# A change to a kernel

A Trainium2 kernel in raw Bass. Each change is traced through the code before it is run; then its result is given, and at the end why.

## The inputs

From the reference program:

~~~python
kernel_name = 'mk_adaln_d2_jaxref_r4_fc2bb1'
~~~

The reference program's inputs, by name, type and shape:

~~~text
L0_attn_x: float32 [4, 1024, 256]
L0_attn_wq_w: float32 [256, 256]
L0_attn_wq_b: float32 [256]
L0_attn_wk_w: float32 [256, 256]
L0_attn_wk_b: float32 [256]
L0_attn_wv_w: float32 [256, 256]
L0_attn_wv_b: float32 [256]
L0_attn_wo_w: float32 [256, 256]
L0_attn_wo_b: float32 [256]
L0_attn_qn_w: float32 [16]
L0_attn_kn_w: float32 [16]
L0_ffn_gate_v: float32 [8, 256]
L0_ffn_gate_g: float32 [8]
L0_ffn_gate_b: float32 [8]
L0_ffn_w1_v: float32 [8, 1024, 256]
L0_ffn_w1_g: float32 [8, 1024]
L0_ffn_b1: float32 [8, 1024]
L0_ffn_w2_v: float32 [8, 256, 1024]
L0_ffn_w2_g: float32 [8, 256]
L0_ffn_b2: float32 [8, 256]
L0_c: float32 [4, 256]
L0_wmod: float32 [256, 1536]
L1_attn_Wqkv: float32 [256, 768]
L1_attn_bqkv: float32 [768]
L1_attn_Wproj: float32 [256, 256]
L1_attn_bproj: float32 [256]
L1_ffn_ln_g: float32 [256]
L1_ffn_ln_b: float32 [256]
L1_ffn_rW: float32 [256, 8]
L1_ffn_rb: float32 [8]
L1_ffn_W1: float32 [8, 256, 512]
L1_ffn_b1: float32 [8, 512]
L1_ffn_W2: float32 [8, 512, 256]
L1_ffn_b2: float32 [8, 256]
L1_c: float32 [4, 256]
L1_wmod: float32 [256, 1536]
~~~

## The kernel

This version passes the check below. Parts that the changes do not touch are left out, as marked.

~~~python
from contextlib import ExitStack
import numpy as np
import concourse.bass as bass
from concourse import mybir
ACT = mybir.ActivationFunctionType
ALU = mybir.AluOpType
AX = mybir.AxisListType
F32 = mybir.dt.float32
BF16 = mybir.dt.bfloat16
F16 = mybir.dt.float16
U32 = mybir.dt.uint32
I32 = mybir.dt.int32
P = 128
B, L, D = 4, 1024, 256
N_TOK = B * L
TILES = N_TOK // P
TPB = L // P
DC = D // P
HEADS, HD = 16, 16
# ... lines 20 to 22 left out
EXPERTS = 8
ROWS = 256
XT = 2 * N_TOK // ROWS + EXPERTS
EPS = 1e-5
NEG = -1e30
SLOTS = 6
KROWS = SLOTS * HD
KAUG = KROWS + 3
QK = 4
HALF = 512
HT = HALF // P
def constants():
# ... lines 35 to 48 left out
    ang = (np.arange(L, dtype=np.float32)[None, :] * inv[(r % HD) // 2][:, None]).astype(np.float32)
# ... lines 50 to 52 left out
class Program:
# ... lines 54 to 56 left out
    def sb(self, ctx, name, shape, dt=F32):
        return ctx.enter_context(self.nc.sbuf_tensor(name, shape, dt))
    def ps(self, ctx, name, shape, dt=F32):
        return ctx.enter_context(self.nc.psum_tensor(name, shape, dt))
    def sem(self, ctx, name):
        handle = ctx.enter_context(self.nc.semaphore(name))
        ctx.callback(lambda: self.nc.gpsimd.sem_clear(handle))
        return handle
# ... lines 65 to 80 left out
    def resident(self, ctx):
        self.x = self.sb(ctx, "x_res", [P, TILES, D])
        self.ident = self.sb(ctx, "ident", [P, P])
# ... lines 84 to 87 left out
        self.mod_col = self.sb(ctx, "mod_col", [P, 2, 12, B])
# ... lines 89 to 91 left out
        self.mod_d = nc.dram_tensor("mod_d", (P, 2, 4, B, D), F32, kind="Internal").ap()
        self.parts_d = nc.dram_tensor("parts_d", (2, 3, QK * P, N_TOK), BF16, kind="Internal").ap()
        self.v_d = nc.dram_tensor("v_d", (2, N_TOK, 2 * D), F32, kind="Internal").ap()
    def setup(self):
        nc, d = self.nc, self.dram
        with ExitStack() as ctx:
            cT = self.sb(ctx, "cT", [P, 2, DC, B])
            sT = self.sb(ctx, "sT", [P, 2, DC, B])
            sgm = self.sb(ctx, "sgm", [P, 2, DC, B])
            sbc = self.sb(ctx, "sbc", [P, 2, DC, B, P])
# ... lines 102 to 104 left out
            mod_row = self.sb(ctx, "mod_row", [P, 2, 4, B, D])
# ... lines 106 to 121 left out
            with nc.Block() as block:
                @block.sync
                def _(sp):
# ... lines 125 to 129 left out
                    sp.dma_start(self.ident[:, :], d["c_ident"]).then_inc(const_in, 16)
# ... lines 131 to 138 left out
                def _(pool):
                    pool.memset(ones[:, :], 1.0).then_inc(ones_set, 1)
                    pool.wait_ge(const_in, 48)
                    pool.tensor_copy(self.ident_bf[:, :], self.ident[:, :]).then_inc(cast, 1)
                    pool.tensor_copy(self.ident_h[:, :], self.ident[:, :]).then_inc(cast, 1)
# ... lines 144 to 150 left out
                def _(dve):
                    dve.wait_ge(sig, 1)
                    nc.vector.tensor_tensor(sT[:, :, :, :], cT[:, :, :, :], sgm[:, :, :, :], ALU.mult).then_inc(silu, 1)
                    dve.wait_ge(silu, 1)
                    dve.wait_ge(ones_set, 1)
                    for l in range(2):
                        for c in range(DC):
                            for b in range(B):
                                nc.vector.tensor_scalar(sbc[:, l, c, b, :], ones[:, :], sT[:, l, c, b:b + 1], None, ALU.mult).then_inc(spread, 1)
                    for l in range(2):
                        dve.wait_ge(col_mm, l + 1)
                        cols = pcol[:, l, 0:12 * B].rearrange("p (m b) -> p m b", b=B)
                        nc.vector.tensor_copy(self.mod_col[:, l, :, :], cols).then_inc(mod_ch, 1)
                        dve.wait_ge(mod_ch, 2 * l + 1)
                        ca = self.mod_col[:, l, :, :].rearrange("p (g six) b -> p g six b", six=6)[:, :, 2:4, :]
                        nc.vector.tensor_scalar(ca, ca, 1.0, None, ALU.add).then_inc(mod_ch, 1)
                    n = 0
                    for l in range(2):
                        for kind in range(4):
                            for bp in range(B // 2):
# ... lines 171 to 173 left out
                                if kind >= 2:
                                    nc.vector.tensor_scalar(dst, src, float(kind - 2), None, ALU.add).then_inc(row_ev, 1)
                                else:
                                    dve.wait_ge(row_ev, n)
                                    m = 4 + 3 * (l * 4 + kind * 2 + bp)
                                    nc.vector.tensor_scalar(gtmp[:, :, :], src, 0.0, 2.0, ALU.is_ge, ALU.mult).then_inc(mod_ch, 1)
                                    dve.wait_ge(mod_ch, m + 1)
                                    nc.vector.tensor_scalar(gtmp[:, :, :], gtmp[:, :, :], -1.0, None, ALU.add).then_inc(mod_ch, 1)
                                    dve.wait_ge(mod_ch, m + 2)
                                    nc.vector.tensor_tensor(dst, gtmp[:, :, :], src, ALU.mult).then_inc(mod_ch, 1)
                                    dve.wait_ge(mod_ch, m + 3)
                                    nc.vector.scalar_tensor_tensor(out=dst, in0=dst, scalar=0.25, in1=gtmp[:, :, :], op0=ALU.max, op1=ALU.mult).then_inc(row_ev, 1)
                                n += 1
                @block.tensor
                def _(pe):
                    pe.wait_ge(silu, 1)
                    for l in range(2):
                        for m in range(12):
                            for c in range(DC):
                                mm = nc.tensor.matmul(pcol[:, l, m * B:(m + 1) * B], wmod[:, l, c, m * P:(m + 1) * P], sT[:, l, c, :],
                                                      start=(c == 0), stop=(c == DC - 1))
                        mm.then_inc(col_mm, 1)
                    pe.wait_ge(spread, 2 * DC * B)
                    n = 0
                    for l in range(2):
                        for kind, at in enumerate((2, 5, 3, 4)):
                            for bp in range(B // 2):
                                if n >= 4:
                                    pe.wait_ge(row_ev, n - 3)
                                for bb in range(2):
                                    for c in range(DC):
                                        mm = nc.tensor.matmul(prow[:, n % 4, bb * D:(bb + 1) * D], sbc[:, l, c, 2 * bp + bb, :],
                                                              wmod[:, l, c, at * D:(at + 1) * D], start=(c == 0), stop=(c == DC - 1))
                                mm.then_inc(row_mm, 1)
                                n += 1
    def project(self, layer):
        nc, d = self.nc, self.dram
        rope = layer == 1
        with ExitStack() as ctx:
# ... lines 213 to 253 stand in the diff
                    with nc.allow_non_contiguous_dma(reason="bias and norm columns"):
                        if rope:
                            sp.dma_start(w[:, :, :], d["L1_attn_Wqkv"].rearrange("(c p) n -> p c n", p=P)).then_inc(w_in, 16)
                            sp.dma_start(bias[:, :], d["L1_attn_bqkv"][0:2 * D].rearrange("(c p) -> p c", p=P)).then_inc(w_in, 16)
                            sp.dma_start(bv[:, :], d["L1_attn_bqkv"][2 * D:3 * D].partition_broadcast(P)).then_inc(w_in, 16)
                            sp.dma_start(cs[:, :, :], d["c_rope"]).then_inc(w_in, 16)
                            sp.dma_start(aux[:, :], d["c_swap"]).then_inc(w_in, 16)
                        else:
                            for j, n in enumerate("qkv"):
                                sp.dma_start(w[:, :, j * D:(j + 1) * D], d[f"L0_attn_w{n}_wT"].rearrange("(c p) n -> p c n", p=P)).then_inc(w_in, 16)
                            for j, n in enumerate("qk"):
                                sp.dma_start(bias[:, 2 * j:2 * j + 2], d[f"L0_attn_w{n}_b"].rearrange("(c p) -> p c", p=P)).then_inc(w_in, 16)
                            sp.dma_start(bv[:, :], d["L0_attn_wv_b"].partition_broadcast(P)).then_inc(w_in, 16)
# ... lines 267 to 414 stand in the diff
            if layer == 0:
                ks = list(range(max(0, i - 1), i + 1))
                for h0 in range(0, HG, 4 // len(ks)):
                    out.append((i, range(h0, h0 + 4 // len(ks)), ks, 0))
            else:
                n = i + 1
                per = 4 if n == 1 else 2 if n == 2 else 1
                for h0 in range(0, HG, per):
                    out.append((i, range(h0, h0 + per), list(range(0, min(n, 4))), 0))
                    if n > 4:
                        out.append((i, range(h0, h0 + per), list(range(4, n)), 1))
        return out
    def exp_units(self, layer):
        out = []
        for c in range(2):
            unit = []
            for j in range(TPB):
                lo, hi = j, (TPB if layer else j + 2)
                lo, hi = max(lo, 4 * c), min(hi, 4 * c + 4)
                if lo < hi:
                    unit.append((j, (lo - 4 * c) * P, (hi - 4 * c) * P))
            out.append(unit)
        return out
    def attend(self, layer):
        nc = self.nc
        with ExitStack() as ctx:
            T = f"a{layer}_"
            SETS = 4
            sb = lambda n, s, t=F32: self.sb(ctx, T + n, s, t)
            sem = lambda n: self.sem(ctx, T + n)
            Ks = [sb(f"Ks{i}", [KAUG, HG, L], BF16) for i in range(SETS)]
            Qs = [sb(f"Qs{i}", [KAUG, HG, L], BF16) for i in range(SETS)]
            V4 = [sb(f"V4{i}", [P, TPB, HG, 2 * HD]) for i in range(SETS)]
            NP = 4
            probs = sb("probs", [P, NP, 2, HALF])
            mx = sb("mx", [P, 2, HG, TPB])
            nm = sb("nm", [P, HG * TPB])
            nmr = sb("nmr", [HG * TPB, P])
            nmp = sb("nmp", [HG * TPB, 3, P], BF16)
            oT = sb("oT", [P, HALF])
# ... lines 455 to 475 left out
            def load(sp, par, b, hg):
                pd = self.parts_d[layer]
                row = lambda base: bass.ds(hg * (HG * HD) + base, HG * HD)
                for dst, base, slots in ((Qs[par], 0, SLOT_Q), (Ks[par], D, SLOT_K)):
                    for s, part in enumerate(slots):
                        src = pd[part, row(base), bass.ds(b * L, L)].rearrange("(g e) n -> e g n", e=HD)
                        sp.dma_start(dst[s * HD:(s + 1) * HD, :, :], src).then_inc(kq_in[par], 16)
                vsrc = self.v_d[layer][bass.ds(b * L, L), bass.ds(hg * (HG * 2 * HD), HG * 2 * HD)].rearrange("(t p) n -> p t n", p=P)
# ... lines 484 to 488 left out
            def pe_max(pe, par, s, u):
                i, hs, ks, part = maxu[u]
# ... lines 491 to 493 left out
                for n, h in enumerate(hs):
                    o = n * cols
                    diag = i in ks
                    mm = nc.tensor.matmul(pmx[:, u % 2, o:o + cols], Qs[par][0:KROWS, h, i * P:(i + 1) * P],
                                          Ks[par][0:KROWS, h, ks[0] * P:ks[0] * P + cols], start=True, stop=not diag, skip_group_check=True)
                    if diag and layer:
                        mm = nc.tensor.matmul(pmx[:, u % 2, o + cols - P:o + cols], self.ident_bf[:, :], mask[:, 0, :], start=False, stop=True, skip_group_check=True)
                    elif diag:
                        mm = nc.tensor.matmul(pmx[:, u % 2, o:o + cols], self.ident_bf[:, :], mask[:, 0, 2 * P - cols:2 * P], start=False, stop=True, skip_group_check=True)
                mm.then_inc(s_done, 1)
            def pe_nmT(pe, s):
                pe.wait_ge(nm_ready, s + 1)
                nc.tensor.transpose(pms[0:HG * TPB, 0:P], nm[:, :], self.ident[:, :]).then_inc(nmT_done, 1)
            def pe_st(pe, par, s, u):
# ... lines 508 to 510 left out
                for hh in range(2):
                    h = 2 * pr + hh
                    out = pst[:, 2 * (u % 2) + hh, :]
                    g0, g1 = c * HALF + q0, c * HALF + q1
                    diag = j * P - c * HALF if layer else q0
                    masked = (0 <= diag) if layer else True
                    mm = nc.tensor.matmul(out[:, q0:q1], Ks[par][:, h, j * P:(j + 1) * P], Qs[par][:, h, g0:g1], start=True, stop=not masked, skip_group_check=True)
                    if masked and layer:
                        mm = nc.tensor.matmul(out[:, diag:diag + P], self.ident_bf[:, :], mask[:, 1, :], start=False, stop=True, skip_group_check=True)
                    elif masked:
                        m0 = g0 - j * P
                        mm = nc.tensor.matmul(out[:, q0:q1], self.ident_bf[:, :], mask[:, 1, m0:m0 + q1 - q0], start=False, stop=True, skip_group_check=True)
                mm.then_inc(st_done, 1)
            def pe_pv(pe, par, s, v):
# ... lines 525 to 528 left out
                for h in range(HG):
                    mm = nc.tensor.matmul(pacc[32 * h:32 * h + 32, q0:q1], V4[par][:, j, h, :], probs[:, (2 * v + h // 2) % NP, h % 2, q0:q1],
                                          start=(k == 0), stop=(k == len(halves[c]) - 1), skip_group_check=True)
                mm.then_inc(pv_done, 1)
            def pe_oT(pe, s, c):
                pe.wait_ge(acc_out, 2 * s + c + 1)
                for t in range(4):
                    tr = nc.tensor.transpose(pms[:, t * P:(t + 1) * P], oT[:, t * P:(t + 1) * P], self.ident[:, :])
                tr.then_inc(oT_done, 1)
            seq = []
            for v in range(NV):
                seq += [("st", 2 * v), ("st", 2 * v + 1)]
                if v:
                    seq.append(("pv", v - 1))
                if v == len(halves[0]) + 1:
                    seq.append(("oT", 0))
            seq.append(("pv", NV - 1))
# ... lines 546 to 556 left out
            def pe_body(pe, par, s, maxes):
                for kind, a in plan:
                    if kind == "st":
                        pe_st(pe, par, s, a)
                    elif kind == "pv":
                        pe_pv(pe, par, s, a)
                    elif kind == "oT":
# ... lines 564 to 567 left out
                    elif maxes and kind == "max":
                        pe_max(pe, (par + 1) % SETS, s + 1, a)
                    elif maxes and kind == "nmT":
                        pe.wait_ge(norm_done, 2 * s + 2)
                        pe_nmT(pe, s + 1)
            def dve_max(dve, s, u):
                i, hs, ks, part = maxu[u]
# ... lines 575 to 577 left out
                nc.vector.tensor_reduce(mx[:, part, hs[0]:hs[0] + len(hs), i], src, AX.X, ALU.max).then_inc(m_done, 1)
# ... lines 579 to 678 left out
    def out_project(self, layer):
        nc, d = self.nc, self.dram
        with ExitStack() as ctx:
# ... lines 682 to 686 left out
            at = sb("at", [P, 2, D])
# ... lines 688 to 690 left out
            ptr = self.ps(ctx, T + "ptr", [P, 2, 512])
            py = self.ps(ctx, T + "py", [P, 2, 512])
            w_in, copied, tr_done, aT_ready, y_done, y_ch, x_done = (sem(n) for n in ("w_in", "copied", "tr_done", "aT_ready", "y_done", "y_ch", "x_done"))
            wname, bname = ("L0_attn_wo_wT", "L0_attn_wo_b") if layer == 0 else ("L1_attn_Wproj", "L1_attn_bproj")
            with nc.Block() as block:
# ... lines 696 to 709 left out
                def _(pe):
                    pe.wait_ge(w_in, 48)
                    with pe.Fori(0, TILES // 2) as r:
                        for par in range(2):
                            t = 2 * r + par
                            pe.wait_ge(copied, t + 1)
                            for c in range(DC):
                                tr = nc.tensor.transpose(ptr[:, par, c * P:(c + 1) * P], at[:, par, c * P:(c + 1) * P], self.ident[:, :])
# ... lines 718 to 720 left out
                            for c in range(DC):
                                mm = nc.tensor.matmul(py[:, par, 0:D], aT[:, par, c, :], wo[:, c, :], start=(c == 0), stop=(c == DC - 1))
                            mm.then_inc(y_done, 1)
                @block.vector
                def _(dve):
                    dve.wait_ge(w_in, 48)
                    dve.sem_inc(x_done, 2)
                    with dve.Fori(0, B) as b:
                        with dve.Fori(0, TPB // 2) as r:
                            for par in range(2):
# ... lines 731 to 737 left out
                                xt = self.x[:, bass.ds(t, 1), :].rearrange("p a d -> p (a d)")
                                nc.vector.tensor_tensor(xt, xt, y[:, par, :], ALU.add).then_inc(x_done, 1)
    def moe(self, layer):
        nc = self.nc
        with ExitStack() as ctx:
# ... lines 743 to 746 left out
            NH = self.NH
# ... lines 748 to 754 left out
            self.slot = self.sb(ctx, T + "slot", [P, 2, TILES], U32)
# ... lines 756 to 768 left out
    def moe_weights(self, layer):
# ... lines 770 to 773 left out
        with ExitStack() as ctx:
# ... lines 775 to 778 left out
            sq = sb("sq", [P, 2048])
# ... lines 780 to 789 left out
            sq1, ss1, sq2, ss2, root, w2_scaled, hi1, lo1, hi2, lo2, ch, gsq, gss, groot, zeroed = (
# ... lines 791 to 793 left out
            with nc.Block() as block:
# ... lines 795 to 845 left out
                def _(pe):
# ... lines 847 to 850 left out
                    for c in range(DC):
                        mm = nc.tensor.matmul(pgs[:, 0:EXPERTS], ones[:, :], sq[:, c * EXPERTS:(c + 1) * EXPERTS], start=(c == 0), stop=(c == DC - 1))
# ... lines 853 to 910 left out
            stats = sb("stats", [P, HT, nc.vector.BN_STATS_DIM])
            mv = sb("mv", [P, HT, 2])
            sd = sb("sd", [P, HT])
            rstd = sb("rstd", [P, HT])
            eps = sb("eps", [P, 1])
# ... lines 916 to 919 left out
            ptr = self.ps(ctx, T + "ptr", [P, 2, 512])
# ... lines 921 to 923 left out
            stats_seen = sem("stats_seen")
# ... lines 925 to 1034 left out
            at = sb("at", [P, TILES])
# ... lines 1036 to 1146 left out
    def moe_tiles(self, layer):
# ... lines 1148 to 1150 left out
        with ExitStack() as ctx:
# ... lines 1152 to 1161 left out
            py = self.ps(ctx, T + "py", [P, 2, 512])
# ... lines 1163 to 1166 left out
            G = NH // 2
# ... lines 1168 to 1343 left out
~~~

## The check

Each version is built for the chip and then run in the instruction-level simulator with its race detector on. The run must end, and the outputs must be finite and agree with the reference within bounds. A version can fail by a data race, a semaphore race, a deadlock, NaN or inf, wrong values, a read of memory that it has not written, or a refusal by the build. The simulator fills memory that was never written with NaN and refuses most reads of bytes that still belong to an earlier tile.

## Change 1, to the kernel above

~~~diff
--- before.py
+++ after.py
@@ -213,41 +213,65 @@
             T = f"p{layer}_"
             sb = lambda n, s, t=F32: self.sb(ctx, T + n, s, t)
             sem = lambda n: self.sem(ctx, T + n)
+            HEADS_CH = P // HD
             w = sb("w", [P, DC, 3 * D])
             bias = sb("bias", [P, QK])
             nw = sb("nw", [P, 2])
             bv = sb("bv", [P, D])
             aux = sb("aux", [P, P])
             cs = sb("cs", [P, 2, L]) if rope else None
-            stats = sb("stats", [P, HT, nc.vector.BN_STATS_DIM])
-            mv = sb("mv", [P, HT, 2])
-            sd = sb("sd", [P, HT])
-            rstd = sb("rstd", [P, HT])
+            stats = sb("stats", [P, 2, nc.vector.BN_STATS_DIM])
+            mv = sb("mv", [P, 4, 2])
+            sd = sb("sd", [P, 4])
+            rstd = sb("rstd", [P, 4])
             eps = sb("eps", [P, 1])
             modb = sb("modb", [P, 2, DC])
-            xn = sb("xn", [P, 2, HT, D])
+            xn = sb("xn", [P, 4, D])
             hT = sb("hT", [P, 2, DC, HALF])
-            u = sb("u", [P, 2, HALF])
-            sq = sb("sq", [P, 2, HALF])
-            rn = sb("rn", [P, 2, HALF])
-            un = sb("un", [P, 2, HALF])
+            raw = sb("raw", [P, 2, HALF]) if not rope else None
+            u = sb("u", [P, 4, HALF])
+            side = sb("side", [P, 2, HALF])
+            rn = sb("rn", [P, 2, HALF]) if rope else sb("rn", [P, 4, HT * HEADS_CH])
+            wide = sb("wide", [P, HALF]) if not rope else None
+            un = sb("un", [P, 4, HALF])
             rem = sb("rem", [P, 2, HALF])
-            part = sb("part", [P, 2, QK, 3, HALF], BF16)
+            part = sb("part", [P, 4, 3, HALF], BF16)
             vt = sb("vt", [P, 2, HT, HEADS, 2 * HD])
             ptr = self.ps(ctx, T + "ptr", [P, 2, 512])
             pqk = self.ps(ctx, T + "pqk", [P, 2, 512])
             pax = self.ps(ctx, T + "pax", [P, 2, 512])
             pv = self.ps(ctx, T + "pv", [P, 2, 512])
-            w_in, vt_set, sd_ready, rstd_ready, rn_ready = (sem(n) for n in ("w_in", "vt_set", "sd_ready", "rstd_ready", "rn_ready"))
-            ln, modc = sem("ln"), sem("modc")
-            xn_ready, tr_done, h_ready, qk_done, v_done = (sem(n) for n in ("xn_ready", "tr_done", "h_ready", "qk_done", "v_done"))
-            u_ready, sq_ready, aux_done, post, un_ready = (sem(n) for n in ("u_ready", "sq_ready", "aux_done", "post", "un_ready"))
-            hi_ready, rem_ready, mid_ready, lo_ready, v_ready = (sem(n) for n in ("hi_ready", "rem_ready", "mid_ready", "lo_ready", "v_ready"))
-            part_out = [sem("part_out0"), sem("part_out1")]
+            w_in, vt_set = sem("w_in"), sem("vt_set")
+            stats_ready, stats_seen, mv_ready, sd_ready, rstd_ready = (sem(n) for n in ("stats_ready", "stats_seen", "mv_ready", "sd_ready", "rstd_ready"))
+            xn_ready, tr_done, mod_ready, h_ready, qk_done, v_done, v_ready = (sem(n) for n in ("xn_ready", "tr_done", "mod_ready", "h_ready", "qk_done", "v_done", "v_ready"))
+            raw_ready, u_ready, side_ready, aux_done, mean_ready, rn_ready = (sem(n) for n in ("raw_ready", "u_ready", "side_ready", "aux_done", "mean_ready", "rn_ready"))
+            rms_ready, wide_ready, spread_done = sem("rms_ready"), sem("wide_ready"), sem("spread_done")
+            un_ready, hi_ready, rem_ready, mid_ready, lo_ready = (sem(n) for n in ("un_ready", "hi_ready", "rem_ready", "mid_ready", "lo_ready"))
+            part_out = [sem(f"part_out{i}") for i in range(4)]
             v_out = [sem("v_out0"), sem("v_out1")]
-            stats_seen = sem("stats_seen")
-            weights = 16 * (9 if not rope else 5)
-            POST = 2 if rope else 3
+            constants_in = 16 * (9 if not rope else 5)
+            UNITS = 2 * QK
+            AHEAD = 6
+            HIGH = 3 if rope else 5
+            LAST = HIGH + 2
+            def unit(b, k, behind):
+                q = k - behind
+                if q < 0:
+                    b, q = b - 1, q + UNITS
+                elif q >= UNITS:
+                    b, q = b + 1, q - UNITS
+                if isinstance(b, int) and not 0 <= b < B:
+                    return None
+                return b, q
+            def run(eng, slot):
+                for k in range(-AHEAD, UNITS):
+                    slot(0, k)
+                with eng.Fori(1, B - 1) as b:
+                    for k in range(UNITS):
+                        slot(b, k)
+                for k in range(UNITS + LAST + 1):
+                    slot(B - 1, k)
+            used = lambda count: not isinstance(count, int) or count > 0
             with nc.Block() as block:
                 @block.sync
                 def _(sp):
@@ -267,148 +291,230 @@
                             sp.dma_start(nw[:, 0:1], d["qn_rep"].rearrange("(p a) -> p a", a=1)).then_inc(w_in, 16)
                             sp.dma_start(nw[:, 1:2], d["kn_rep"].rearrange("(p a) -> p a", a=1)).then_inc(w_in, 16)
                             sp.dma_start(aux[:, :], d["c_heads"]).then_inc(w_in, 16)
-                    for half in range(2):
-                        sp.sem_inc(v_out[half], 16)
-                        sp.sem_inc(part_out[half], 16)
                     pd = self.parts_d[layer].rearrange("s (c p) n -> p c s n", p=P)
                     vd = self.v_d[layer].rearrange("(t p) n -> p t n", p=P)
                     with sp.Fori(0, B) as b:
-                        for half in range(2):
-                            n = 2 * b + half
-                            sp.wait_ge(v_ready, HT * n + HT)
-                            sp.dma_start(vd[:, bass.ds(n * HT, HT), :], vt[:, half, :, :, :].rearrange("p t h e -> p t (h e)")).then_inc(v_out[half], 16)
-                            sp.wait_ge(lo_ready, QK * n + QK)
-                            for ch in range(QK):
-                                sp.dma_start(pd[:, ch, :, bass.ds(n * HALF, HALF)], part[:, half, ch, :, :]).then_inc(part_out[half], 16)
+                        for q in range(UNITS):
+                            n, half = UNITS * b + q, q // QK
+                            sp.wait_ge(lo_ready, n + 1)
+                            sp.dma_start(pd[:, q % QK, :, bass.ds((2 * b + half) * HALF, HALF)], part[:, q % 4, :, :]).then_inc(part_out[q % 4], 16)
+                            if q % QK == QK - 1:
+                                sp.wait_ge(v_ready, n + 1)
+                                sp.dma_start(vd[:, bass.ds((2 * b + half) * HT, HT), :], vt[:, half, :, :, :].rearrange("p t h e -> p t (h e)")).then_inc(v_out[half], 16)
                     for half in range(2):
-                        sp.wait_ge(v_out[half], 16 * B + 16)
-                        sp.wait_ge(part_out[half], 16 * QK * B + 16)
+                        sp.wait_ge(v_out[half], 16 * B)
+                    for i in range(4):
+                        sp.wait_ge(part_out[i], 16 * 2 * B)
                 @block.gpsimd
                 def _(pool):
                     pool.memset(vt[:, :, :, :, HD + 1:2 * HD], 0.0).then_inc(vt_set, 1)
                     pool.memset(vt[:, :, :, :, HD:HD + 1], 1.0).then_inc(vt_set, 1)
                     pool.memset(eps[:, :], EPS).then_inc(vt_set, 1)
+                    pool.wait_ge(w_in, constants_in)
+                    def slot(b, k):
+                        if not rope and (at := unit(b, k, 1)):
+                            n, q = UNITS * at[0] + at[1], at[1]
+                            pool.wait_ge(u_ready, n + 1)
+                            if used(n - 1):
+                                pool.wait_ge(aux_done, n - 1)
+                            nc.gpsimd.tensor_tensor(side[:, q % 2, :], u[:, q % 4, :], u[:, q % 4, :], ALU.mult).then_inc(side_ready, 1)
+                        if rope and (at := unit(b, k, 1)):
+                            n, q = UNITS * at[0] + at[1], at[1]
+                            half = q // QK
+                            pool.wait_ge(u_ready, n + 1)
+                            if used(n - 1):
+                                pool.wait_ge(un_ready, n - 1)
+                            nc.gpsimd.tensor_tensor(side[:, q % 2, :], u[:, q % 4, :], cs[:, 0, half * HALF:(half + 1) * HALF], ALU.mult).then_inc(side_ready, 1)
+                        if at := unit(b, k, LAST):
+                            n, q = UNITS * at[0] + at[1], at[1]
+                            pool.wait_ge(mid_ready, n + 1)
+                            nc.gpsimd.tensor_tensor(part[:, q % 4, 2, :], rem[:, q % 2, :], part[:, q % 4, 1, :], ALU.subtract).then_inc(lo_ready, 1)
+                    run(pool, slot)
                 @block.vector
                 def _(dve):
-                    dve.wait_ge(w_in, weights)
+                    dve.wait_ge(w_in, constants_in)
                     dve.wait_ge(vt_set, 2)
-                    with dve.Fori(0, B) as b:
-                        for half in range(2):
-                            n = 2 * b + half
-                            xt = lambda t: self.x[:, bass.ds(TPB * b + HT * half + t, 1), :].rearrange("p a d -> p (a d)")
-                            K = 2 * HT
-                            for t in range(HT):
-                                nc.vector.bn_stats(stats[:, t, :], xt(t)).then_inc(ln, 1)
-                            dve.wait_ge(ln, K * n + HT)
+                    def slot(b, k):
+                        norm = unit(b, k, -AHEAD)
+                        if norm:
+                            n, q = UNITS * norm[0] + norm[1], norm[1]
+                            nc.vector.bn_stats(stats[:, q % 2, :], self.x[:, bass.ds(n, 1), :].rearrange("p a d -> p (a d)")).then_inc(stats_ready, 1)
+                        if not rope and (at := unit(b, k, 5)):
+                            n, q = UNITS * at[0] + at[1], at[1]
+                            ch = q % QK
+                            dve.wait_ge(spread_done, n + 1)
+                            if used(n - 3):
+                                dve.wait_ge(rem_ready, n - 3)
+                            nc.vector.scalar_tensor_tensor(out=un[:, q % 4, :], in0=u[:, q % 4, :], scalar=nw[:, ch // 2:ch // 2 + 1], in1=pax[:, 1, :],
+                                                           op0=ALU.mult, op1=ALU.mult).then_inc(un_ready, 1)
+                        if at := unit(b, k, 1):
+                            n, q = UNITS * at[0] + at[1], at[1]
+                            half, t = q // QK, q % QK
+                            dve.wait_ge(v_done, n + 1)
+                            if t == 0 and used(at[0]):
+                                dve.wait_ge(v_out[half], 16 * at[0])
+                            nc.vector.tensor_tensor(vt[:, half, t, :, 0:HD], pv[:, q % 2, 0:D].rearrange("p (h e) -> p h e", e=HD),
+                                                    bv[:, :].rearrange("p (h e) -> p h e", e=HD), ALU.add).then_inc(v_ready, 1)
+                            if not rope:
+                                dve.wait_ge(raw_ready, n + 1)
+                                if used(n - 3):
+                                    dve.wait_ge(un_ready, n - 3)
+                                nc.vector.tensor_scalar(u[:, q % 4, :], raw[:, q % 2, :], 1e4, -1e4, ALU.min, ALU.max).then_inc(u_ready, 1)
+                        if norm:
+                            n, q = UNITS * norm[0] + norm[1], norm[1]
+                            dve.wait_ge(stats_ready, n + 1)
                             dve.sem_inc(stats_seen, 1)
-                            for t in range(HT):
-                                nc.vector.bn_aggr(mv[:, t, :], stats[:, t, :]).then_inc(ln, 1)
-                            dve.wait_ge(ln, K * n + 2 * HT)
+                            nc.vector.bn_aggr(mv[:, q % 4, :], stats[:, q % 2, :]).then_inc(mv_ready, 1)
+                        if at := unit(b, k, HIGH + 1):
+                            n, q = UNITS * at[0] + at[1], at[1]
+                            dve.wait_ge(hi_ready, n + 1)
+                            if used(n - 1):
+                                dve.wait_ge(lo_ready, n - 1)
+                            nc.vector.tensor_tensor(rem[:, q % 2, :], un[:, q % 4, :], part[:, q % 4, 0, :], ALU.subtract).then_inc(rem_ready, 1)
+                        if at := unit(b, k, 2):
+                            n, q = UNITS * at[0] + at[1], at[1]
+                            half = q // QK
+                            dve.wait_ge(aux_done, n + 1)
+                            if not rope:
+                                nc.vector.tensor_scalar(rn[:, q % 4, :], pax[:, 0, 0:HT * HEADS_CH], 1.0 / HD, EPS, ALU.mult, ALU.max).then_inc(mean_ready, 1)
+                            else:
+                                nc.vector.tensor_tensor(rn[:, q % 2, :], pax[:, q % 2, :], cs[:, 1, half * HALF:(half + 1) * HALF], ALU.mult).then_inc(mean_ready, 1)
+                        if not rope and (at := unit(b, k, 3)):
+                            n, q = UNITS * at[0] + at[1], at[1]
+                            dve.wait_ge(rms_ready, n + 1)
+                            nc.vector.reciprocal(rn[:, q % 4, :], rn[:, q % 4, :]).then_inc(rn_ready, 1)
+                        if at := unit(b, k, 1 - AHEAD):
+                            n, q = UNITS * at[0] + at[1], at[1]
                             dve.wait_ge(sd_ready, n + 1)
-                            nc.vector.reciprocal(rstd[:, :], sd[:, :]).then_inc(rstd_ready, 1)
+                            nc.vector.reciprocal(rstd[:, q % 4:q % 4 + 1], sd[:, q % 4:q % 4 + 1]).then_inc(rstd_ready, 1)
+                        if rope and (at := unit(b, k, 2)):
+                            n, q = UNITS * at[0] + at[1], at[1]
+                            dve.wait_ge(side_ready, n + 1)
+                            dve.wait_ge(mean_ready, n + 1)
+                            if used(n - 3):
+                                dve.wait_ge(rem_ready, n - 3)
+                            nc.vector.tensor_tensor(un[:, q % 4, :], side[:, q % 2, :], rn[:, q % 2, :], ALU.add).then_inc(un_ready, 1)
+                        if at := unit(b, k, 1 - AHEAD):
+                            n, q = UNITS * at[0] + at[1], at[1]
                             dve.wait_ge(rstd_ready, n + 1)
-                            for t in range(HT):
-                                nc.vector.tensor_scalar(xn[:, half, t, :], xt(t), mv[:, t, 0:1], rstd[:, t:t + 1], ALU.subtract, ALU.mult).then_inc(xn_ready, 1)
-                            for t in range(HT):
-                                dve.wait_ge(v_done, HT * n + t + 1)
-                                if t == 0:
-                                    dve.wait_ge(v_out[half], 16 * b + 16)
-                                nc.vector.tensor_tensor(vt[:, half, t, :, 0:HD], pv[:, t % 2, 0:D].rearrange("p (h e) -> p h e", e=HD),
-                                                        bv[:, :].rearrange("p (h e) -> p h e", e=HD), ALU.add).then_inc(v_ready, 1)
-                                m = QK * n + t
-                                ch, g = t, t % 2
-                                if not rope:
-                                    dve.wait_ge(qk_done, m + 1)
-                                    nc.vector.tensor_scalar(un[:, g, :], pqk[:, g, :], bias[:, ch:ch + 1], 1e4, ALU.add, ALU.min).then_inc(post, 1)
-                                    dve.wait_ge(post, POST * m + 1)
-                                    nc.vector.tensor_scalar(u[:, g, :], un[:, g, :], -1e4, None, ALU.max).then_inc(u_ready, 1)
-                                    dve.wait_ge(aux_done, m + 1)
-                                    nc.vector.tensor_scalar(rn[:, g, :], pax[:, g, :], 1.0 / HD, EPS, ALU.mult, ALU.max).then_inc(post, 1)
-                                    dve.wait_ge(rn_ready, m + 1)
-                                    nc.vector.reciprocal(rn[:, g, :], rn[:, g, :]).then_inc(post, 1)
-                                    dve.wait_ge(post, POST * m + 3)
-                                    nc.vector.scalar_tensor_tensor(out=un[:, g, :], in0=u[:, g, :], scalar=nw[:, ch // 2:ch // 2 + 1], in1=rn[:, g, :],
-                                                                   op0=ALU.mult, op1=ALU.mult).then_inc(un_ready, 1)
-                                else:
-                                    dve.wait_ge(u_ready, m + 1)
-                                    nc.vector.tensor_tensor(sq[:, g, :], u[:, g, :], cs[:, 0, half * HALF:(half + 1) * HALF], ALU.mult).then_inc(post, 1)
-                                    dve.wait_ge(aux_done, m + 1)
-                                    nc.vector.tensor_tensor(rn[:, g, :], pax[:, g, :], cs[:, 1, half * HALF:(half + 1) * HALF], ALU.mult).then_inc(post, 1)
-                                    dve.wait_ge(post, POST * m + 2)
-                                    nc.vector.tensor_tensor(un[:, g, :], sq[:, g, :], rn[:, g, :], ALU.add).then_inc(un_ready, 1)
-                                dve.wait_ge(hi_ready, m + 1)
-                                nc.vector.tensor_tensor(rem[:, g, :], un[:, g, :], part[:, half, ch, 0, :], ALU.subtract).then_inc(rem_ready, 1)
-                                dve.wait_ge(mid_ready, m + 1)
-                                nc.vector.tensor_tensor(part[:, half, ch, 2, :], rem[:, g, :], part[:, half, ch, 1, :], ALU.subtract).then_inc(lo_ready, 1)
+                            if used(n - 3):
+                                dve.wait_ge(tr_done, n - 3)
+                            nc.vector.tensor_scalar(xn[:, q % 4, :], self.x[:, bass.ds(n, 1), :].rearrange("p a d -> p (a d)"), mv[:, q % 4, 0:1], rstd[:, q % 4:q % 4 + 1],
+                                                    ALU.subtract, ALU.mult).then_inc(xn_ready, 1)
+                    run(dve, slot)
                 @block.scalar
                 def _(act):
-                    act.wait_ge(w_in, weights)
+                    act.wait_ge(w_in, constants_in)
                     act.wait_ge(vt_set, 3)
-                    with act.Fori(0, B) as b:
-                        for half in range(2):
-                            n = 2 * b + half
-                            if half == 0:
+                    def slot(b, k):
+                        if not rope and (at := unit(b, k, 4)):
+                            n, q = UNITS * at[0] + at[1], at[1]
+                            act.wait_ge(rn_ready, n + 1)
+                            if used(n):
+                                act.wait_ge(spread_done, n)
+                            nc.scalar.activation(wide[:, :].rearrange("p (g e) -> p g e", e=HD), rn[:, q % 4, :].unsqueeze(2).broadcast_to([P, HT * HEADS_CH, HD]),
+                                                 ACT.Copy).then_inc(wide_ready, 1)
+                        if not rope and (at := unit(b, k, 3)):
+                            n, q = UNITS * at[0] + at[1], at[1]
+                            act.wait_ge(mean_ready, n + 1)
+                            nc.scalar.activation(rn[:, q % 4, :], rn[:, q % 4, :], ACT.Sqrt, bias=eps[:, :]).then_inc(rms_ready, 1)
+                        if at := unit(b, k, 1 - AHEAD):
+                            n, q = UNITS * at[0] + at[1], at[1]
+                            act.wait_ge(mv_ready, n + 1)
+                            nc.scalar.activation(sd[:, q % 4:q % 4 + 1], mv[:, q % 4, 1:2], ACT.Sqrt, bias=eps[:, :]).then_inc(sd_ready, 1)
+                        if at := unit(b, k, 2 - AHEAD):
+                            n, q = UNITS * at[0] + at[1], at[1]
+                            half, t = q // HT, q % HT
+                            if q == 0:
+                                if used(n):
+                                    act.wait_ge(h_ready, n)
                                 for j in range(2):
-                                    nc.scalar.activation(modb[:, j, :], self.mod_col[:, layer, 2 * j:2 * j + 2, bass.ds(b, 1)].rearrange("p c a -> p (c a)"),
-                                                         ACT.Copy).then_inc(modc, 1)
-                                act.wait_ge(modc, 2 * b + 2)
-                            act.wait_ge(ln, 2 * HT * n + 2 * HT)
-                            nc.scalar.activation(sd[:, :], mv[:, :, 1], ACT.Sqrt, bias=eps[:, :]).then_inc(sd_ready, 1)
-                            for t in range(HT):
-                                act.wait_ge(tr_done, HT * n + t + 1)
-                                for c in range(DC):
-                                    a = nc.scalar.activation(hT[:, half, c, t * P:(t + 1) * P], ptr[:, t % 2, c * P:(c + 1) * P], ACT.Identity,
-                                                             bias=modb[:, 0, c:c + 1], scale=modb[:, 1, c:c + 1])
-                                a.then_inc(h_ready, 1)
-                            for ch in range(QK):
-                                m, g = QK * n + ch, ch % 2
-                                if not rope:
-                                    act.wait_ge(u_ready, m + 1)
-                                    nc.scalar.activation(sq[:, g, :], u[:, g, :], ACT.Square).then_inc(sq_ready, 1)
-                                    act.wait_ge(post, POST * m + 2)
-                                    nc.scalar.activation(rn[:, g, :], rn[:, g, :], ACT.Sqrt, bias=eps[:, :]).then_inc(rn_ready, 1)
-                                else:
-                                    act.wait_ge(qk_done, m + 1)
-                                    nc.scalar.activation(u[:, g, :], pqk[:, g, :], ACT.Identity, bias=bias[:, ch:ch + 1]).then_inc(u_ready, 1)
-                                act.wait_ge(un_ready, m + 1)
-                                if ch == 0:
-                                    act.wait_ge(part_out[half], 16 * QK * b + 16)
-                                nc.scalar.activation(part[:, half, ch, 0, :], un[:, g, :], ACT.Copy).then_inc(hi_ready, 1)
-                                act.wait_ge(rem_ready, m + 1)
-                                nc.scalar.activation(part[:, half, ch, 1, :], rem[:, g, :], ACT.Copy).then_inc(mid_ready, 1)
+                                    nc.scalar.activation(modb[:, j, :], self.mod_col[:, layer, 2 * j:2 * j + 2, bass.ds(at[0], 1)].rearrange("p c a -> p (c a)"),
+                                                         ACT.Copy).then_inc(mod_ready, 1)
+                                act.wait_ge(mod_ready, 2 * at[0] + 2)
+                            act.wait_ge(tr_done, n + 1)
+                            for c in range(DC):
+                                a = nc.scalar.activation(hT[:, half, c, t * P:(t + 1) * P], ptr[:, q % 2, c * P:(c + 1) * P], ACT.Identity,
+                                                         bias=modb[:, 0, c:c + 1], scale=modb[:, 1, c:c + 1])
+                            a.then_inc(h_ready, 1)
+                        if at := unit(b, k, 0):
+                            n, q = UNITS * at[0] + at[1], at[1]
+                            ch = q % QK
+                            act.wait_ge(qk_done, n + 1)
+                            if not rope:
+                                if used(n - 1):
+                                    act.wait_ge(u_ready, n - 1)
+                                nc.scalar.activation(raw[:, q % 2, :], pqk[:, q % 2, :], ACT.Identity, bias=bias[:, ch:ch + 1]).then_inc(raw_ready, 1)
+                            else:
+                                if used(n - 3):
+                                    act.wait_ge(un_ready, n - 3)
+                                nc.scalar.activation(u[:, q % 4, :], pqk[:, q % 2, :], ACT.Identity, bias=bias[:, ch:ch + 1]).then_inc(u_ready, 1)
+                        if at := unit(b, k, HIGH):
+                            n, q = UNITS * at[0] + at[1], at[1]
+                            act.wait_ge(un_ready, n + 1)
+                            left = 2 * at[0] + q // 4
+                            if used(left):
+                                act.wait_ge(part_out[q % 4], 16 * left)
+                            nc.scalar.activation(part[:, q % 4, 0, :], un[:, q % 4, :], ACT.Copy).then_inc(hi_ready, 1)
+                        if at := unit(b, k, HIGH + 1):
+                            n, q = UNITS * at[0] + at[1], at[1]
+                            act.wait_ge(rem_ready, n + 1)
+                            nc.scalar.activation(part[:, q % 4, 1, :], rem[:, q % 2, :], ACT.Copy).then_inc(mid_ready, 1)
+                    run(act, slot)
                 @block.tensor
                 def _(pe):
-                    pe.wait_ge(w_in, weights)
-                    with pe.Fori(0, B) as b:
-                        for half in range(2):
-                            n = 2 * b + half
+                    pe.wait_ge(w_in, constants_in)
+                    def slot(b, k):
+                        if at := unit(b, k, 2 - AHEAD):
+                            n, q = UNITS * at[0] + at[1], at[1]
+                            pe.wait_ge(xn_ready, n + 1)
+                            if used(n - 1):
+                                pe.wait_ge(h_ready, n - 1)
+                            for c in range(DC):
+                                tr = nc.tensor.transpose(ptr[:, q % 2, c * P:(c + 1) * P], xn[:, q % 4, c * P:(c + 1) * P], self.ident[:, :])
+                            tr.then_inc(tr_done, 1)
+                        if rope and (at := unit(b, k, 1)):
+                            n, q = UNITS * at[0] + at[1], at[1]
+                            pe.wait_ge(u_ready, n + 1)
+                            if used(n - 1):
+                                pe.wait_ge(mean_ready, n - 1)
+                            nc.tensor.matmul(pax[:, q % 2, :], aux[:, :], u[:, q % 4, :], start=True, stop=True).then_inc(aux_done, 1)
+                        if not rope and (at := unit(b, k, 2)):
+                            n, q = UNITS * at[0] + at[1], at[1]
+                            pe.wait_ge(side_ready, n + 1)
+                            if used(n):
+                                pe.wait_ge(mean_ready, n)
                             for t in range(HT):
-                                pe.wait_ge(xn_ready, HT * n + t + 1)
-                                if t >= 2:
-                                    pe.wait_ge(h_ready, HT * n + t - 1)
-                                for c in range(DC):
-                                    tr = nc.tensor.transpose(ptr[:, t % 2, c * P:(c + 1) * P], xn[:, half, t, c * P:(c + 1) * P], self.ident[:, :])
-                                tr.then_inc(tr_done, 1)
-                            pe.wait_ge(h_ready, HT * n + HT)
+                                mm = nc.tensor.matmul(pax[:, 0, t * HEADS_CH:(t + 1) * HEADS_CH], side[:, q % 2, t * P:(t + 1) * P],
+                                                      aux[:, :].rearrange("p (h e) -> p h e", e=HD)[:, :, 0], start=True, stop=True)
+                            mm.then_inc(aux_done, 1)
+                        if at := unit(b, k, 0):
+                            n, q = UNITS * at[0] + at[1], at[1]
+                            half, ch = q // QK, q % QK
+                            if ch == 0:
+                                pe.wait_ge(h_ready, n + HT)
+                            if used(n - 1):
+                                if rope:
+                                    pe.wait_ge(u_ready, n - 1)
+                                else:
+                                    pe.wait_ge(raw_ready, n - 1)
+                            for c in range(DC):
+                                mm = nc.tensor.matmul(pqk[:, q % 2, :], w[:, c, ch * P:(ch + 1) * P], hT[:, half, c, :], start=(c == 0), stop=(c == DC - 1))
+                            mm.then_inc(qk_done, 1)
+                            if used(n - 1):
+                                pe.wait_ge(v_ready, n - 1)
+                            for c in range(DC):
+                                mm = nc.tensor.matmul(pv[:, q % 2, 0:D], hT[:, half, c, ch * P:(ch + 1) * P], w[:, c, 2 * D:3 * D], start=(c == 0), stop=(c == DC - 1))
+                            mm.then_inc(v_done, 1)
+                        if not rope and (at := unit(b, k, 4)):
+                            n, q = UNITS * at[0] + at[1], at[1]
+                            pe.wait_ge(wide_ready, n + 1)
+                            if used(n):
+                                pe.wait_ge(un_ready, n)
                             for t in range(HT):
-                                ch, g = t, t % 2
-                                m = QK * n + ch
-                                if t >= 2:
-                                    pe.wait_ge(un_ready, m - 1)
-                                for c in range(DC):
-                                    mm = nc.tensor.matmul(pqk[:, g, :], w[:, c, ch * P:(ch + 1) * P], hT[:, half, c, :], start=(c == 0), stop=(c == DC - 1))
-                                mm.then_inc(qk_done, 1)
-                                if t >= 2:
-                                    pe.wait_ge(v_ready, HT * n + t - 1)
-                                for c in range(DC):
-                                    mm = nc.tensor.matmul(pv[:, t % 2, 0:D], hT[:, half, c, t * P:(t + 1) * P], w[:, c, 2 * D:3 * D], start=(c == 0), stop=(c == DC - 1))
-                                mm.then_inc(v_done, 1)
-                                if not rope:
-                                    pe.wait_ge(sq_ready, m + 1)
-                                    nc.tensor.matmul(pax[:, g, :], aux[:, :], sq[:, g, :], start=True, stop=True).then_inc(aux_done, 1)
-                                else:
-                                    pe.wait_ge(u_ready, m + 1)
-                                    nc.tensor.matmul(pax[:, g, :], aux[:, :], u[:, g, :], start=True, stop=True).then_inc(aux_done, 1)
+                                mm = nc.tensor.matmul(pax[:, 1, t * P:(t + 1) * P], wide[:, t * P:(t + 1) * P], self.ident[:, :], start=True, stop=True)
+                            mm.then_inc(spread_done, 1)
+                    run(pe, slot)
     def max_units(self, layer):
         out = []
         for i in range(TPB):
~~~

### Trace

1. Hunks in order.
   - Tiles: `stats`, `mv`, `sd`, `rstd`, `xn`, `u`, `un` and `part` become 2- or 4-slot rings. `raw` and `wide` are new, `side` replaces `sq`, and `rn` becomes [P,4,32] when not rope.
   - Semaphores: a new set, with `part_out` now four.
   - Helpers: `unit`, `run`, `used`.
   - SP: one part DMA per unit, and the v DMA every fourth.
   - Pool: gains the `side` product and the low part.
   - DVE, ACT, PE: rewritten as skewed slots. `pax` bank 0 takes head sums and bank 1 the spread (layer 0).

2. Does `unit`/`run` visit each unit exactly once? UNITS=8, B=4.
   - Behind -6: prologue k=-6..7 gives units 0..13. Loop b=1, k=0 gives (1,6), and k=2 gives (2,0). Loop b=2, k=7 gives q=13, that is (3,5). The tail has k=0, 1 giving (3,6), (3,7); k=2 gives b=4, which returns None.
   - Behind 7 (layer 0 LAST): prologue k=7 gives (0,0). Loop b=1, k=0 gives q=-7, that is (0,1). The tail runs k=0..15, and k=14 gives (3,7).
   - At k=-6, behind 5 gives b=-1, so None. A result (0,0) is a nonempty tuple and so truthy. Every stage gets 32 units.

3. Can a symbolic wait go negative, since `used` is always true there? The earliest symbolic units come at b=1, k=0. Behind 5 gives n=3, so `n - 3`=0. Behind 6 gives n=2, so `n - 1`=1. `left` is at least 0. None is negative.

4. SP and DMA semaphores.
   - For unit n, `left = 2 * at[0] + q // 4` counts earlier uses of slot q%4: unit 4 gives 1, unit 8 gives 2, unit 31 gives 7.
   - The next DMA of a slot needs `lo_ready`, which follows `mid_ready`, `hi_ready` and ACT's `part_out` wait. So only one DMA per semaphore is in flight, and 16*left cannot be met by a mixture.
   - The final counts are 8*16=128=`16 * 2 * B`. `v_out[half]` gets one DMA per b, gated by `16 * at[0]`; the end is 64. The old pre-increments went together with their +16 terms.
   - Part columns use `(2 * b + half) * HALF` with channel q%4, as before.

5. The LayerNorm front on DVE, unit m in slot m-6. Is `mv[m%4]` overwritten while `xn` of m-4 still reads it?
   - The `tr_done` wait in slot m-7 reaches only unit m-6, which is not enough.
   - The `sd_ready` wait in slot m-7 is for unit m-2. ACT issues that `sd` after its own wait, one slot earlier, for `tr_done` of unit m-4, and PE transposed that unit after `xn_ready`.
   - First case: m=4 in slot -2 follows the slot -3 wait for sd of unit 2, which follows ACT slot -4's wait for transpose 0. Ordered.
   - `stats[m%2]`: the aggregate of m-2 is known complete through `sd_ready` of m-2. `rstd` and `sd` follow from the same chain, and `xn` from `tr_done, n - 3`.
   - RAW is covered by `stats_ready`, `sd_ready` and `rstd_ready`.

6. `hT`: unit n=8b+4h+t is written after `tr_done, n + 1`. The last old reader is the v matmul of unit 8(b-1)+4h+3. For t=0 that is n-5, on PE slot n-5; the transpose of n is in slot n-4, later on PE. The Trainium skill on TensorE states that matmuls complete in program order, and a transpose is a matmul, so `tr_done` covers the read. Readers wait `h_ready, n + HT`. `modb` is rewritten after `h_ready, n` and read after `mod_ready`.

7. PSUM banks.
   - `ptr`, `pqk`, `pv` alternate by q%2, freed by `h_ready`, `raw_ready`/`u_ready` and `v_ready`, each at n-1, which means unit n-2 is finished.
   - Layer 0 `pax` bank 0 waits `mean_ready, n` and bank 1 `un_ready, n`; each has one reader, already finished. Layer 1 waits `mean_ready, n - 1`.
   - Do four `start=True` matmuls per bank destroy one another? The PSUM page says that the flag clears bits, not data; columns are disjoint and each group is a single matmul, so all four results stay.

8. Layer 0 arithmetic.
   - `side` slice [128 channels, 128 tokens] transposed, times every sixteenth column of `aux`, gives [token, 8 heads]. The old code divided `aux` sums by HD for every row of a head, so its columns agree within a head; the constant's lines are left out.
   - `rn` index t*8+h broadcast over 16 gives `wide[token, t*128 + channel]`. Multiplying its transpose by the identity gives [channel, token] in bank 1, which is the layout of `u`.
   - The clamp is still bias, min, max. The formula is unchanged.

9. Ring reuse.
   - Layer 0: `u` waits `un_ready, n - 3`, and un of n-4 follows the pool's read through aux, mean, rms, wide and spread. `raw` waits `u_ready, n - 1`. `side` waits `aux_done, n - 1`. `rn` n is written in slot n+2, after the slot n+1 wait for spread of n-4. `wide` waits `spread_done, n`.
   - Both layers: `un` waits `rem_ready, n - 3`, and hi precedes rem. `rem` waits `lo_ready, n - 1`, which follows mid.
   - Layer 1: does `rn[q%2]` overwrite what un of n-2 reads? In slot n+2, rem (behind 4) waits `hi_ready` of n-2 before that write, and hi waited `un_ready`. `side` waits `un_ready, n - 1`, and `u` waits `un_ready, n - 3`. Closed.

10. Deadlock, layer 0, a steady slot k.
    - DVE needs spread k-5 (PE k-1), v k-1 (PE k-1), hi k-6 (ACT k-1), lo k-8 (pool k-1), aux k-2 (PE k), rms k-3 (ACT k), sd k+5 (ACT k).
    - PE's aux in slot k needs the side of pool k-1 and the mean of DVE k-1. ACT's sqrt follows `wide`, whose `rn` comes from DVE k-1.
    - ACT's hi needs un of DVE k, and mid needs rem of DVE k; both stand before DVE's aux and rms waits. PE's spread k-4 needs `wide` of ACT k and un k-5 of DVE k.
    - Pool's side needs `u` of DVE k, issued early. No edge returns.
    - Layer 1: PE aux k-1 needs ACT k-1; DVE un k-2 needs pool k-1; ACT hi k-3 needs DVE k-1. No cycle.
    - SP's v wait (DVE slot n+1) comes before lo of the same unit.

11. Legality and space. Pool touches only SBUF. The `scalar_tensor_tensor` and vt add read one PSUM tensor each. PSUM stays at 8 banks. `part` halves by 12288 bytes and `xn` by 4096; growth in `u` and `un` (4096 each), `raw` and `wide` is smaller together with the cut in `rn`. The zero-step activation source names only written bytes. Whether the AP methods `unsqueeze` and `broadcast_to` exist is not shown by other printed lines.

12. No step yields a fault. The riskiest access is the reuse of `mv` and `rstd` rings in the prologue, closed by `act.wait_ge(tr_done, n + 1)` standing before the next `sd`. The remaining doubt is the builder's handling of the new operand forms. The forecast is a pass.

Verdict before the run: it passes the check (chance of passing: 83 in 100).

### Result

The version deadlocked.

~~~text
DeadlockException: Deadlock detected!
simulate(): machine quiescent with 7 timeline(s) still parked — deadlock:
  Core 0: DVE waits for SP, SP waits for PL, PL waits for DVE.
  The program has branches, so an instruction said to be still to come may never run.
  Core 0: DVE is stuck at I-900 (TensorTensor, kernel.py:356): p0_v_out0 (Sem152) is 0 and must be >= 16. SP I-413 (DMACopy, kernel.py:303) would add 16, but comes 6 instructions after I-19930, where SP is stuck.
  Core 0: SP is stuck at I-19930 (FusedRegOps, just before kernel.py:300): p0_lo_ready (Sem147) is 2 and must be >= 3. PL I-510 (TensorTensor, kernel.py:331) adds 1 on each pass of its loop, and PL is stuck in that loop at I-517; 22 more instructions would add to it.
  Core 0: PL is stuck at I-517 (RegisterAlu, just before kernel.py:320): p0_u_ready (Sem135) is 8 and must be >= 9. DVE I-846 (TensorScalarPtr, kernel.py:362) adds 1 on each pass of its loop, and DVE is stuck in that loop at I-900; 16 more instructions would add to it.
  Core 0: ACT is stuck at I-1533 (Activation, kernel.py:462): p0_rem_ready (Sem145) is 3 and must be >= 4. DVE I-858 (TensorTensor, kernel.py:373) adds 1 on each pass of its loop, and DVE is stuck in that loop at I-900; 21 more instructions would add to it.
  Core 0: PE is stuck at I-2087 (EventSemaphore, just before kernel.py:474): p0_xn_ready (Sem127) is 14 and must be >= 15. DVE I-873 (TensorScalarPtr, kernel.py:402) adds 1 on each pass of its loop, and DVE is stuck in that loop at I-900; 10 more instructions would add to it.
~~~

## Trying a fix

Layer 0's DVE, in slot 9, waits `v_out0` >= 16 before overwriting half 0 with unit 8. SP would issue that v DMA only after `lo_ready` 4, at q=3, and is parked earlier, at `lo_ready` 3 with 2 present. With `LAST` = 7, pool makes low part 2 in slot 9, but first waits `u_ready` 9, which DVE issues after the blocked v add. DVE waits for SP, SP for pool, pool for DVE. The change set this off: it ties the v DMA to low parts seven slots behind. ACT's `rem_ready` 4 and PE's `xn_ready` 15 only follow. A repair in SP's queue alone must send v before SP waits for low part 2. Before low part 0 it needs only `v_ready` 4, DVE slot 4. `part_out` has enough slack: `hi` n in slot n+5 needs low part n-4 from slot n+3.

~~~diff
--- before.py
+++ after.py
@@ -297,9 +297,9 @@
                         for q in range(UNITS):
                             n, half = UNITS * b + q, q // QK
+                            if q % QK == 0:
+                                sp.wait_ge(v_ready, n + QK)
+                                sp.dma_start(vd[:, bass.ds((2 * b + half) * HT, HT), :], vt[:, half, :, :, :].rearrange("p t h e -> p t (h e)")).then_inc(v_out[half], 16)
                             sp.wait_ge(lo_ready, n + 1)
                             sp.dma_start(pd[:, q % QK, :, bass.ds((2 * b + half) * HALF, HALF)], part[:, q % 4, :, :]).then_inc(part_out[q % 4], 16)
-                            if q % QK == QK - 1:
-                                sp.wait_ge(v_ready, n + 1)
-                                sp.dma_start(vd[:, bass.ds((2 * b + half) * HT, HT), :], vt[:, half, :, :, :].rearrange("p t h e -> p t (h e)")).then_inc(v_out[half], 16)
                     for half in range(2):
                         sp.wait_ge(v_out[half], 16 * B)
~~~

The first v DMA now depends only on four v adds, so DVE slot 9 can proceed. Half 1 follows low part 3 from pool slot 10 and is needed in slot 13. In layer 1 the v adds finish in slot n+4, before low part n in slot n+5, so the new wait closes no cycle. Counts stay 64 per `v_out` and 128 per `part_out`. The remaining risk is a race or wrong value in the steady loop or layer 1, hidden so far. Chance of passing: 88 in 100.

The patched version passed the check.

The run confirms that issuing the v store before the half's first `lo_ready` wait lets both layers finish with correct values; it was not run on a chip. The patch cures the fault: SP's new wait is met by DVE slot n+4, before low part n is due. It gives up little: half 1's store, ready in slot 8, still stands behind low part 3 of pool slot 10, ahead of DVE slot 13. One sentence of the try needs mending: ACT's `rem_ready` 4 does not only follow. Low part 3 needs `mid` 3, which waits for the `rem` of unit 3, and DVE issues that `rem` in slot 9 after the blocked v add. With the v DMA behind `lo_ready` 4 this is a second circle, so putting pool's low part ahead of its `side` product would not have been enough.

## Why change 1 failed

An in-order queue makes every wait printed before a DMA a condition of that DMA. A store that frees a buffer therefore cannot stand behind a wait whose producer depends, directly or through other engines, on the refill of that buffer or on work queued behind it. Before the change SP issued the v DMA ahead of the half's low-part wait, so the DMA that frees the buffer did not stand behind that wait. A chip would hang too: program order and counts close the circle on any schedule, and the Trainium skill on debugging hangs lists unsatisfiable semaphore waits as a cause.

The trace in hindsight. Step 10 failed: its "No edge returns" is false. Its list of what DVE needs omits `v_out`, and its close, "SP's v wait (DVE slot n+1) comes before lo of the same unit", tests whether SP's v wait delays it. The damaging direction is SP's earlier `lo_ready` waits delaying the DMA on which DVE depends. Step 4 recorded "gated by `16 * at[0]`" and checked totals only, so step 12's pass rested on an untested edge.

The printed numbers were enough: vt of unit n+5 is written in slot n+6, while lo of unit n arrives in slot n+7 with `LAST`=7. Slots alone do not order two engines; the circle closes because lo of unit 3 needs rem of unit 3, which stands after the vt add in DVE slot 9. In layer 1 `LAST`=5, so lo of unit 3 is due in slot 8, before DVE slot 9; that layer likely escapes even with the failing order, which no run reached there.

The earlier kernel had a second protection: DVE itself finished a half's low parts before a later half's vt.

To carry over. When a change skews stages over slots, include the in-order DMA queue in the cycle check: for each buffer-free wait, find every wait printed before the freeing DMA and compare its producer's slot, and place in that slot, with the waiter's. Where the producer is later, follow its own waits back: it is a deadlock if they lead to an instruction queued behind the waiter.
